# A change to a kernel

A Trainium2 kernel in raw Bass. Each change is traced through the code before it is run; then its result is given, and at the end why.

## The inputs

From the reference program:

~~~python
kernel_name = 'mk_recurrent_d1_jaxref_r4_b70172'
_drawn_inputs = setup_inputs
def setup_inputs(seed: int=0):
    np.random.seed(seed)
    _w = jnp.asarray
    def _L0_attn_setup():
        import jax, jax.numpy as jnp
        import numpy as np
        NUM_HEADS = 16
        key = jax.random.key(seed)
        ks = jax.random.split(key, 11)
        B, S, D = (4, 256, 256)
        M = 128
        hd = D // NUM_HEADS
        s = 0.02
        return {'x': jax.random.normal(ks[0], (B, S, D), jnp.float32), 'Wq': jax.random.normal(ks[1], (D, D), jnp.float32) * s, 'bq': jax.random.normal(ks[2], (D,), jnp.float32) * s, 'Wk': jax.random.normal(ks[3], (D, D), jnp.float32) * s, 'bk': jax.random.normal(ks[4], (D,), jnp.float32) * s, 'Wv': jax.random.normal(ks[5], (D, D), jnp.float32) * s, 'bv': jax.random.normal(ks[6], (D,), jnp.float32) * s, 'Wo': jax.random.normal(ks[7], (D, D), jnp.float32) * s, 'bo': jax.random.normal(ks[8], (D,), jnp.float32) * s, 'rel_k': jax.random.normal(ks[9], (2 * M + 1, hd), jnp.float32), 'rel_v': jax.random.normal(ks[10], (2 * M + 1, hd), jnp.float32)}
    _L0_attn_in = _L0_attn_setup()
    def _L0_ffn_setup():
        import jax, jax.numpy as jnp
        import numpy as np
        D = 256
        H = 1024
        E = 8
        B, N = (2, 512)
        key = jax.random.key(seed)
        ks = jax.random.split(key, 5)
        x = jax.random.normal(ks[0], (B, N, D), dtype=jnp.float32)
        W1 = jax.random.normal(ks[1], (E, D, H), dtype=jnp.float32) / np.sqrt(D)
        W2 = jax.random.normal(ks[2], (E, H, D), dtype=jnp.float32) / np.sqrt(H)
        Wg = jax.random.normal(ks[3], (D, E), dtype=jnp.float32) / np.sqrt(D)
        bg = jax.random.normal(ks[4], (E,), dtype=jnp.float32) * 0.01
        return {'x': x, 'W1': W1, 'W2': W2, 'Wg': Wg, 'bg': bg}
    _L0_ffn_in = _L0_ffn_setup()
    _d = {'L0_attn_x': _L0_attn_in['x'], 'L0_attn_Wq': _L0_attn_in['Wq'], 'L0_attn_bq': _L0_attn_in['bq'], 'L0_attn_Wk': _L0_attn_in['Wk'], 'L0_attn_bk': _L0_attn_in['bk'], 'L0_attn_Wv': _L0_attn_in['Wv'], 'L0_attn_bv': _L0_attn_in['bv'], 'L0_attn_Wo': _L0_attn_in['Wo'], 'L0_attn_bo': _L0_attn_in['bo'], 'L0_attn_rel_k': _L0_attn_in['rel_k'], 'L0_attn_rel_v': _L0_attn_in['rel_v'], 'L0_ffn_W1': _L0_ffn_in['W1'], 'L0_ffn_W2': _L0_ffn_in['W2'], 'L0_ffn_Wg': _L0_ffn_in['Wg'], 'L0_ffn_bg': _L0_ffn_in['bg']}
    _x0 = _d['L0_attn_x']
    _d['L0_attn_x'] = jax.random.normal(jax.random.fold_in(jax.random.key(seed), 1), (2, 2048, 256), dtype=_x0.dtype)
    del _x0
    return _d
def setup_inputs(seed=0):
    import zlib
    import numpy as np
    out = dict(_drawn_inputs(seed))
    spreads = {}
    factors = {'L0_attn_Wq': 4.998,
     'L0_attn_bq': 8.0,
     'L0_attn_Wk': 8.0,
     'L0_attn_bk': 64.0,
     'L0_attn_Wv': 8.0,
     'L0_attn_bv': 25.07,
     'L0_attn_bo': 7.984,
     'L0_attn_rel_k': 4.4,
     'L0_ffn_bg': 7.518}
    for name, (base, spread) in spreads.items():
        noise = np.random.default_rng([zlib.crc32(name.encode()), seed]).standard_normal(out[name].shape)
        drawn = base * np.exp(spread * noise) if base else spread * noise
        out[name] = jnp.asarray(drawn.astype(out[name].dtype))
    for name, factor in factors.items():
        out[name] = (out[name] * factor).astype(out[name].dtype)
    return out
~~~

## The kernel

This version passes the check below. Parts that the changes do not touch are left out, as marked.

~~~python
from contextlib import ExitStack
import concourse.bass as bass
from concourse import mybir
F32 = mybir.dt.float32
BF16 = mybir.dt.bfloat16
I32 = mybir.dt.int32
ALU = mybir.AluOpType
ACT = mybir.ActivationFunctionType
AX_X = mybir.AxisListType.X
P = 128
B, S, D = 2, 2048, 256
HEADS, HD = 16, 16
NBH = HEADS * B
NB = S // P
TILES = B * S // P
DC = D // P
M = 128
NE, FF = 8, 1024
FC = FF // P
XT = TILES + NE - 1
# ... lines 21 to 26 stand in the diff
SHIFTS = 6
ALLROWS = ROWS + SHIFTS
BAND = 3 * P
RELS = 2 * M + 1
WIN = 4 * P
NEARW = 2 * M
CH = 4
CW = S // CH
# ... lines 35 to 42 stand in the diff
    out = []
    for b in blocks:
# ... lines 45 to 49 left out
def wait(eng, sem, value):
    if not (isinstance(value, int) and value <= 0):
        eng.wait_ge(sem, value)
def chain(eng, sem):
    count = [0]
# ... lines 55 to 59 left out
def project(nc, io, dram, con, lg_all):
    CT = 4
# ... lines 62 to 68 left out
    with ExitStack() as ctx:
        def sb(name, shape, dt):
            return ctx.enter_context(nc.sbuf_tensor(name, shape, dt))
        def sem(name):
            return ctx.enter_context(nc.semaphore(name))
# ... lines 74 to 85 left out
        xn = [sb(f"xn{h}", [P, CT, D], F32) for h in range(2)]
# ... lines 87 to 103 left out
        ident_set = sem("ident_set")
# ... lines 105 to 124 left out
        xn_v = dram["xn"].rearrange("(t p) d -> p t d", p=P)
# ... lines 126 to 318 left out
                            mm = nc.tensor.transpose(tp[k % 2][:, d * P:(d + 1) * P], xn[half][:, k, d * P:(d + 1) * P], con["ident"][:, :])
# ... lines 320 to 354 left out
        def sb(name, shape, dt):
            return ctx.enter_context(nc.sbuf_tensor(name, shape, dt))
        def sem(name):
            return ctx.enter_context(nc.semaphore(name))
# ... lines 359 to 362 left out
        before = sb("before", [P, P], BF16)
# ... lines 364 to 370 left out
        base = sb("base", [P, TILES, NE], F32)
# ... lines 372 to 374 left out
        first = sb("first", [P, NE], F32)
# ... lines 376 to 448 left out
def attend(nc, io, dram, con, pos_i, attn):
    with ExitStack() as ctx:
        def sb(name, shape, dt):
            return ctx.enter_context(nc.sbuf_tensor(name, shape, dt))
        def sem(name):
            return ctx.enter_context(nc.semaphore(name))
        def two(name, shape, dt):
            return [sb(f"{name}{i}", shape, dt) for i in range(2)]
        q_front = two("q_front", [ROWS, S], BF16)
        k_front = two("k_front", [ROWS, S], BF16)
        q_back = two("q_back", [ALLROWS, S], BF16)
        k_left = two("k_left", [ALLROWS, S], BF16)
        k_right = two("k_right", [ALLROWS, S], BF16)
# ... lines 462 to 489 stand in the diff
        prel = ctx.enter_context(nc.psum_tensor("prel", [P, 512], F32))
        pband = ctx.enter_context(nc.psum_tensor("pband", [P, 512], F32))
        psmall = ctx.enter_context(nc.psum_tensor("psmall", [P, 512], F32))
        pnear = psmall[:, 0:NEARW]
        prow = psmall[0:SHIFTS, NEARW:512].bitcast(BF16)
        const_in = sem("const_in")
        const_set = sem("const_set")
# ... lines 497 to 500 left out
        v_in = sem("v_in")
        v_built = sem("v_built")
        s1_mm = sem("s1_mm")
        s1_used = sem("s1_used")
        r_mm = sem("r_mm")
        r_evac = sem("r_evac")
        ends_done = sem("ends_done")
        sides_done = sem("sides_done")
        rel_out = [sem(f"rel_out{r}") for r in range(4)]
# ... lines 510 to 521 stand in the diff
        exp_done = sem("exp_done")
        pv_done = sem("pv_done")
        bandT_mm = sem("bandT_mm")
        bandT_evac = sem("bandT_evac")
# ... lines 526 to 533 stand in the diff
        norm_done = sem("norm_done")
        row_in = [sem(f"row_in{i}") for i in range(2)]
        sorted_out = [sem(f"sorted_out{i}") for i in range(2)]
        class Step:
            def __init__(self, hb, off):
                self.dn, self.s = divmod(off, NB)
                self.hb = hb
                self.par = self.dn % 2
                self.head = hb + self.dn // 2
                self.n = hb * 2 + self.dn
                self.r, self.g = divmod(self.s, CH)
                self.valid = not isinstance(hb, int) or 0 <= self.n < NBH
            def count(self, per, more):
                return self.sum(2 * per, self.dn * per + more)
            def count2(self, per, more):
                return self.sum(per, self.dn // 2 * per + more)
            def sum(self, per, more):
                return self.hb * per + more if more else (self.hb - 1) * per + per
        def at_start(hb):
            return isinstance(hb, int) and hb == 0
        def at_end(hb):
            return isinstance(hb, int) and hb == HEADS - 1
        def loop(eng, step):
            for off in range(-NB, 2 * NB):
                step(0, off)
            with eng.Fori(1, HEADS - 1) as hb:
                for off in range(2 * NB):
# ... lines 561 to 573 stand in the diff
                def step(hb, off):
                    if at_start(hb) and off == 1 - NB:
                        sp.dma_start(rv_ends[:, 0, :], io["rel_v"][0, :].partition_broadcast(P)).then_inc(const_in, 16)
                        sp.dma_start(rv_ends[:, 1, :], io["rel_v"][2 * M, :].partition_broadcast(P)).then_inc(const_in, 16)
                        sp.wait_ge(const_set, 1)
                        sp.dma_start(rv_win[:, 0, 0:HD], io["rel_v"][0, :].partition_broadcast(P)).then_inc(const_in, 16)
# ... lines 580 to 586 stand in the diff
                            wait(sp, s1_mm, x.count(64, -64))
                            sp.dma_start(q_front[x.par][:, :], pair_rows(q_tab, x)).then_inc(qf_in[x.par], 16)
                            sp.dma_start(k_front[x.par][:, :], pair_rows(k_tab, x)).then_inc(kf_in[x.par], 16)
                    if off % NB == 2:
                        x = Step(hb, off)
                        if x.valid:
                            wait(sp, st_mm, x.count(64, -64))
# ... lines 594 to 609 stand in the diff
                    x = Step(hb, off + LAG_R - 7)
# ... lines 611 to 617 stand in the diff
                        if r == 0:
                            sp.dma_start(band[x.par][:, 0, P:BAND], sheared(dram["rel"], x.par, 0, 1, WIN, WIN - 1, 2 * P, BAND - P)[:, 0, :]).then_inc(rel_in[x.par][r], 16)
                        if r == 3:
                            sp.dma_start(band[x.par][:, NB - 1, 0:BAND - P], sheared(dram["rel"], x.par, NB - 1, 1, WIN, WIN - 1, P, BAND - P)[:, 0, :]).then_inc(rel_in[x.par][r], 16)
                    z = Step(hb, off - 13)
# ... lines 623 to 626 left out
                    x = Step(hb, off + LAG_R - 3)
                    r = x.r
                    if x.valid:
                        sp.wait_ge(sides_done, x.count(4, r + 1))
# ... lines 631 to 636 stand in the diff
                    return bass.AP(tensor=t.tensor, offset=t.offset + (par * NB + s) * P * width + first,
                                   ap=[[step_p, P], [P * width, count], [1, length]])
                loop(sp, step)
            @block.gpsimd
# ... lines 641 to 663 stand in the diff
                    return nc.gpsimd.tensor_tensor(dst, src, zero[:, :, :], ALU.add)
# ... lines 665 to 678 stand in the diff
                        k = y.count(20, 5 * y.r)
# ... lines 680 to 688 stand in the diff
                        pool.wait_ge(shift_link, k + 1)
                        copied(t[:, :, :, 0], sh[:, :, :]).then_inc(shift_link, 1)
                        pool.wait_ge(shift_link, k + 2)
                        nc.gpsimd.tensor_tensor(sh[:, :, :], sh[:, :, :], t[:, :, :, 0], ALU.subtract).then_inc(shift_link, 1)
                        pool.wait_ge(shift_link, k + 3)
                        copied(t[:, :, :, 1], sh[:, :, :]).then_inc(shift_link, 1)
                        pool.wait_ge(shift_link, k + 4)
# ... lines 696 to 701 stand in the diff
                        ends = rel[x.r % 2][:, :, M:M + RELS:RELS - 1]
                        copied(rel_ends[x.par][:, 4 * x.r:4 * x.r + 4, 0:2], ends).then_inc(ends_done, 1)
# ... lines 704 to 721 stand in the diff
            @block.tensor
            def _(pe):
                def step(hb, off):
                    a = Step(hb, off)
                    t = Step(hb, off - LAG_T)
                    x = Step(hb, off + LAG_R)
# ... lines 728 to 734 stand in the diff
                        if w.valid:
                            wait(pe, winT_evac, w.count(16, w.s + 1))
                        for g in range(CH):
                            mm = nc.tensor.transpose(prow[0:SHIFTS, g * P:(g + 1) * P], shb[y.r % 2][:, g, :], con["ident_bf"][:, :])
# ... lines 739 to 787 stand in the diff
                    for u in range(CH):
                        if a.valid:
                            if a.s == 0 and u == 0:
# ... lines 791 to 826 stand in the diff
                        wait(pe, winT_evac, t.count(16, t.s))
                        if off % CH == 1 and y.valid:
                            pe.wait_ge(rows_copied, y.count(4, y.r + 1))
# ... lines 830 to 846 stand in the diff
                for p in range(2):
                    nc.vector.memset(k_left[p][ROWS:ALLROWS, :], 0.0).then_inc(shift_set, 1)
                    nc.vector.memset(k_right[p][ROWS:ALLROWS, :], 1.0).then_inc(shift_set, 1)
                dve.wait_ge(shift_set, 4)
# ... lines 851 to 867 stand in the diff
                        nc.vector.tensor_tensor(lm[:, :, :], lm[:, :, :], rel_ends[last.par][:, four, :], ALU.add).then_inc(max_link, 1)
# ... lines 869 to 893 stand in the diff
                                    ins = nc.vector.tensor_tensor_reduce(dst, src, dst, 1.0, LOWEST, ALU.add, ALU.max, peak)
# ... lines 895 to 902 stand in the diff
                    if o.s == NB - 1 and o.valid:
                        back = prel[:, :].rearrange("p (r g d) -> p r g d", r=CH, g=CH)
                        rv = rden[:, :].rearrange("p (r g) -> p r g", r=CH)
                        dve.wait_ge(back_mm, o.count(1, 1))
# ... lines 907 to 909 left out
                        nc.vector.tensor_tensor(dst, back[:, :, :, 0:HD], rv.unsqueeze(3).to_broadcast([P, CH, CH, HD]), ALU.mult).then_inc(norm_done, 1)
                loop(dve, step)
# ... lines 912 to 932 stand in the diff
                            before = Step(hb, off + LAG_R - 8)
                            wait(act, rel_out[before.r], before.count(16, 16) if before.valid else 0)
                            wait(act, ends_done, x.count(4, x.r - 1))
# ... lines 936 to 966 stand in the diff
        def sb(name, shape, dt):
            return ctx.enter_context(nc.sbuf_tensor(name, shape, dt))
        def sem(name):
            return ctx.enter_context(nc.semaphore(name))
        def two(name, shape, dt):
            return [sb(f"{name}{i}", shape, dt) for i in range(2)]
# ... lines 973 to 983 left out
        px = ctx.enter_context(nc.psum_tensor("px", [P, 512], F32))
        ph = [ctx.enter_context(nc.psum_tensor(f"ph{i}", [P, 512], F32)) for i in range(2)]
        pt = [ctx.enter_context(nc.psum_tensor(f"pt{i}", [P, 512], F32)) for i in range(2)]
        py = ctx.enter_context(nc.psum_tensor("py", [P, 512], F32))
# ... lines 988 to 1011 left out
        with nc.Block() as block:
            @block.sync
            def _(sp):
# ... lines 1015 to 1046 left out
                        mm = nc.tensor.transpose(pa[h][:, d * P:(d + 1) * P], at[h][:, d * P:(d + 1) * P], con["ident"][:, :])
# ... lines 1048 to 1069 left out
                        mm = nc.tensor.transpose(px[:, d * P:(d + 1) * P], xs[h][:, d * P:(d + 1) * P], con["ident"][:, :])
# ... lines 1071 to 1084 left out
                        mm = nc.tensor.transpose(pt[half][:, k * P:(k + 1) * P], hid[h][:, j * P:(j + 1) * P], con["ident"][:, :])
# ... lines 1086 to 1195 left out
    GROUP = 4
    GROUPS = TILES // GROUP
    with ExitStack() as ctx:
        def sb(name, shape, dt):
            return ctx.enter_context(nc.sbuf_tensor(name, shape, dt))
        def sem(name):
            return ctx.enter_context(nc.semaphore(name))
# ... lines 1203 to 1249 left out
        return nc.dram_tensor(name, shape, dt, kind="Internal").ap()
    dram = dict(
        q_stack=scratch("q_stack", [HEADS, ROWS, B * S], BF16),
        k_stack=scratch("k_stack", [HEADS, ROWS, B * S], BF16),
        v=scratch("v_pairs", [NBH, P, NB, HD], F32),
        rel=scratch("rel_scores", [2, NB, P, WIN], F32),
        band_p=scratch("band_probs", [2, NB, P, BAND], F32),
        xn=scratch("x_norm", [TILES * P, D], F32),
# ... lines 1258 to 1261 left out
        def sb(name, shape, dt):
            return ctx.enter_context(nc.sbuf_tensor(name, shape, dt))
        con = dict(ident=sb("ident", [P, P], F32), ident_bf=sb("ident_bf", [P, P], BF16), rel_k=sb("rel_k", [ROWS, RELS], BF16))
# ... lines 1265 to 1298 left out
~~~

## The check

Each version is built for the chip and then run in the instruction-level simulator with its race detector on. The run must end, and the outputs must be finite and agree with the reference within bounds. A version can fail by a data race, a semaphore race, a deadlock, NaN or inf, wrong values, a read of memory that it has not written, or a refusal by the build. The simulator fills memory that was never written with NaN and refuses most reads of bytes that still belong to an earlier tile.

## Change 1, to the kernel above

~~~diff
--- before.py
+++ after.py
@@ -21,6 +21,7 @@
 EPS = 1e-5
 SCALE = HD ** -0.5
 LOWEST = -3.0e38
+NO_KEY = -1.0e9
 QTERM = (0, 0, 0, 1, 1, 2)
 KTERM = (0, 1, 2, 0, 1, 0)
 ROWS = len(QTERM) * HD
@@ -35,8 +36,6 @@
 LAG_R = 14
 LAG_T = 18
 LAG_O = LAG_T + 5
-def order(s):
-    return s // CH + CH * (s % CH)
 def band_blocks(i):
     return [j for j in (i - 1, i, i + 1) if 0 <= j < NB]
 def runs(blocks):
@@ -462,28 +461,27 @@
         rel = two("rel", [P, CH, WIN], F32)
         band = two("band", [P, NB, BAND], F32)
         pwin = two("pwin", [P, CH, NEARW], F32)
-        band_T = two("band_T", [P, CH, BAND], F32)
-        pwin_T = two("pwin_T", [P, CH, NEARW], F32)
-        clip_T = sb("clip_T", [P, CH, 2, P], F32)
-        clip_mask = sb("clip_mask", [P, 2, P], F32)
-        far_T = two("far_T", [P, CH, CW], F32)
-        v_raw = sb("v_raw", [P, NB, HD], F32)
+        pwin_T = sb("pwin_T", [P, 2, S], F32)
+        clip_T = sb("clip_T", [P, 2 * (NB - 1), P], F32)
+        clip_mask = sb("clip_mask", [P, 2, P], BF16)
+        probs_T = two("probs_T", [P, S], F32)
         v_far = [two(f"v_far{k}", [P, NB, 32], F32) for k in range(2)]
         v_near = two("v_near", [P, NB, 32], F32)
         rv_ends = sb("rv_ends", [P, 2, HD], F32)
         rv_win = sb("rv_win", [P, CH, 32], F32)
-        part = two("part", [P, NB, 3, CH], F32)
+        part = sb("part", [P, NB, 3, CH], F32)
         lm = sb("lm", [P, CH, 3], F32)
         rmax = two("rmax", [P, NB], F32)
-        negm = two("negm", [P, NB], F32)
         rel_ends = two("rel_ends", [P, NB, 3], F32)
         sh = sb("sh", [P, CH, 2], F32)
         shb = two("shb", [P, CH, SHIFTS], BF16)
-        outT = sb("outT", [P, CW], F32)
         rden = sb("rden", [P, NB], F32)
         zero = sb("zero", [P, CH, 2], F32)
-        neg_scale = sb("neg_scale", [P, 1], F32)
-        row = two("row", [P, D], F32)
+        outT = pwin_T[:, 0, S - CW:S]
+        v_raw = pwin_T[:, 1, S - CW:S - CW + NB * HD].rearrange("p (i d) -> p i d", d=HD)
+        GROUP = CH * WIN // D
+        rows = [rel[p][:, :, :].rearrange("p g w -> p (g w)").rearrange("p (t d) -> p t d", d=D) for p in range(2)]
+        FIRST_ROW = 23
         ps1 = [ctx.enter_context(nc.psum_tensor(f"ps1_{i}", [P, 512], F32)) for i in range(2)]
         pst = [ctx.enter_context(nc.psum_tensor(f"pst{i}", [P, 512], F32)) for i in range(2)]
         pout = ctx.enter_context(nc.psum_tensor("pout", [P, 512], F32))
@@ -510,12 +508,11 @@
         rel_in = [[sem(f"rel_in{p}{r}") for r in range(4)] for p in range(2)]
         max_link = sem("max_link")
         rmax_ready = sem("rmax_ready")
-        negm_ready = sem("negm_ready")
         shift_link = sem("shift_link")
         shift_ready = sem("shift_ready")
         rows_tp = sem("rows_tp")
         rows_copied = sem("rows_copied")
-        band_exp = sem("band_exp")
+        band_ready = sem("band_ready")
         prob_out = [sem(f"prob_out{r}") for r in range(4)]
         win_in = [sem(f"win_in{i}") for i in range(2)]
         st_mm = sem("st_mm")
@@ -526,8 +523,8 @@
         winT_mm = sem("winT_mm")
         winT_evac = sem("winT_evac")
         clip_ready = sem("clip_ready")
-        clip_used = sem("clip_used")
-        band_pv = sem("band_pv")
+        near_pv = sem("near_pv")
+        all_pv = sem("all_pv")
         out_evac = sem("out_evac")
         back_mm = sem("back_mm")
         den_ready = sem("den_ready")
@@ -561,13 +558,17 @@
                     step(hb, off)
             for off in range(2 * NB + LAG_O):
                 step(HEADS - 1, off)
-        def far_pieces(j, g):
+        def pieces(j, g, kinds):
             blocks = range(CH * g, CH * g + CH)
-            out = []
-            for right, sel in ((1, [i for i in blocks if i <= j - 2]), (0, [i for i in blocks if i >= j + 2])):
-                if sel:
-                    out.append((right, (sel[0] - CH * g) * P, (sel[-1] + 1 - CH * g) * P))
-            return out
+            sel = dict(left=[i for i in blocks if i >= j + 2], right=[i for i in blocks if i <= j - 2],
+                       near=[i for i in blocks if abs(i - j) <= 1])
+            return [(kind, (sel[kind][0] - CH * g) * P, (sel[kind][-1] + 1 - CH * g) * P) for kind in kinds if sel[kind]]
+        FAR = ("right", "left")
+        ALL = ("near", "right", "left")
+        def near_columns(j):
+            bl = band_blocks(j)
+            return bl[0] * P, (bl[-1] + 1) * P
+        CONSTS = 18
         with nc.Block() as block:
             @block.sync
             def _(sp):
@@ -580,7 +581,7 @@
                         sp.dma_start(rv_win[:, 1, 0:HD], io["rel_v"][0:M, :]).then_inc(const_in, 16)
                         sp.dma_start(rv_win[:, 2, 0:HD], io["rel_v"][M:2 * M, :]).then_inc(const_in, 16)
                         sp.dma_start(rv_win[:, 3, 0:HD], io["rel_v"][2 * M, :].partition_broadcast(P)).then_inc(const_in, 16)
-                        sp.wait_ge(const_set, 22)
+                        sp.wait_ge(const_set, CONSTS + 2)
                     if off % NB == 0:
                         x = Step(hb, off + NB)
                         if x.valid:
@@ -594,16 +595,25 @@
                             sp.dma_start(q_back[x.par][0:ROWS, :], pair_rows(q_tab, x)).then_inc(back_in[x.par], 16)
                             sp.dma_start(k_left[x.par][0:ROWS, :], pair_rows(k_tab, x)).then_inc(back_in[x.par], 16)
                             sp.dma_start(k_right[x.par][0:ROWS, :], pair_rows(k_tab, x)).then_inc(back_in[x.par], 16)
+                    if off % NB == 4:
+                        x = Step(hb, off)
+                        if x.valid:
+                            wait(sp, near_pv, x.count(2, -2))
                             wait(sp, v_built, x.count(1, 0))
-                            sp.dma_start(v_raw[:, :, :], v_tab[x.n]).then_inc(v_in, 16)
-                    if at_end(hb) and off < TILES:
-                        wait(sp, sorted_out[off % 2], 16 * (off // 2))
-                        sp.dma_start(row[off % 2][:, :], dram["xn"][off * P:(off + 1) * P, :]).then_inc(row_in[off % 2], 16)
+                            sp.dma_start(v_raw, v_tab[x.n]).then_inc(v_in, 16)
+                    tok = off - FIRST_ROW + 1
+                    if at_end(hb) and 0 <= tok < TILES and tok % GROUP == 0:
+                        k = tok // GROUP
+                        if k < 2:
+                            sp.wait_ge(rel_out[2 + k], NBH * 16)
+                        else:
+                            sp.wait_ge(sorted_out[k % 2], 16 * GROUP * (k // 2))
+                        sp.dma_start(rows[k % 2], xn_v[:, tok:tok + GROUP, :]).then_inc(row_in[k % 2], 16)
                     if off % CH != 1:
                         return
                     y = Step(hb, off - 9)
                     if y.valid:
-                        sp.wait_ge(band_exp, y.count(16, 4 * y.r + 4))
+                        sp.wait_ge(band_ready, y.count(16, 4 * y.r + 4))
                         wait(sp, win_in[y.r % 2], y.count(32, 16 * (y.r // 2 + 1) - 32))
                         sp.dma_start(dram["band_p"][y.par, 4 * y.r:4 * y.r + 4].rearrange("s p w -> p s w"),
                                      band[y.par][:, 4 * y.r:4 * y.r + 4, :]).then_inc(prob_out[y.r], 16)
@@ -611,7 +621,7 @@
                     r = x.r
                     if x.valid:
                         sp.wait_ge(rel_out[r], x.count(16, 16))
-                        wait(sp, bandT_mm, x.count(16, 4 * r + 4 - 32))
+                        wait(sp, bandT_mm, x.count(16, min(4 * r + 5, NB) - 32))
                         wait(sp, prob_out[r], x.count(16, -16))
                         s0, s1 = 4 * r + (r == 0), 4 * r + 4 - (r == 3)
                         sp.dma_start(band[x.par][:, s0:s1, :], sheared(dram["rel"], x.par, s0, s1 - s0, WIN, WIN - 1, P, BAND)).then_inc(rel_in[x.par][r], 16)
@@ -631,6 +641,7 @@
                         wait(sp, rel_in[x.par][r], x.count2(32 if r in (0, 3) else 16, 0))
                         sp.dma_start(dram["rel"][x.par, 4 * r:4 * r + 4].rearrange("s p w -> p s w"), rel[r % 2][:, :, :]).then_inc(rel_out[r], 16)
                 q_tab, k_tab, v_tab = dram["q_stack"], dram["k_stack"], dram["v"]
+                xn_v = dram["xn"].rearrange("(t p) d -> p t d", p=P)
                 def pair_rows(t, x):
                     return t[x.head, :, x.par * S:(x.par + 1) * S]
                 def sheared(t, par, s, count, width, step_p, first, length):
@@ -641,23 +652,22 @@
             def _(pool):
                 pool.memset(rv_win[:, :, :], 0.0).then_inc(const_set, 1)
                 pool.memset(zero[:, :, :], 0.0).then_inc(const_set, 1)
+                pool.memset(part[:, :, :, :], LOWEST).then_inc(const_set, 1)
                 for p in range(2):
                     pool.memset(rel_ends[p][:, :, :], 0.0).then_inc(const_set, 1)
                     pool.memset(rel[p][:, :, 0:1], 0.0).then_inc(const_set, 1)
-                    pool.memset(part[p][:, :, :, :], LOWEST).then_inc(const_set, 1)
-                    pool.memset(band[p][:, 0, 0:P], 0.0).then_inc(const_set, 1)
-                    pool.memset(band[p][:, NB - 1, BAND - P:BAND], 0.0).then_inc(const_set, 1)
+                    pool.memset(band[p][:, 0, 0:P], NO_KEY).then_inc(const_set, 1)
+                    pool.memset(band[p][:, NB - 1, BAND - P:BAND], NO_KEY).then_inc(const_set, 1)
                     for v in (v_far[0][p], v_far[1][p], v_near[p]):
                         pool.memset(v[:, :, HD:HD + 1], 1.0)
                         pool.memset(v[:, :, HD + 1:32], 0.0).then_inc(const_set, 1)
                 pool.memset(clip_mask[:, :, :], 1.0).then_inc(const_set, 1)
-                pool.memset(neg_scale[:, :], -SCALE).then_inc(const_set, 1)
-                pool.wait_ge(const_set, 20)
-                pool.affine_select(out=clip_mask[:, 0, :], in_=clip_mask[:, 0, :], compare_op=ALU.is_gt, fill=0.0, base=0,
+                pool.wait_ge(const_set, CONSTS)
+                pool.affine_select(out=clip_mask[:, 1, :], in_=clip_mask[:, 1, :], compare_op=ALU.is_gt, fill=0.0, base=0,
                                    pattern=[[1, P]], channel_multiplier=-1).then_inc(const_set, 1)
-                pool.affine_select(out=clip_mask[:, 1, :], in_=clip_mask[:, 1, :], compare_op=ALU.is_ge, fill=0.0, base=0,
+                pool.affine_select(out=clip_mask[:, 0, :], in_=clip_mask[:, 0, :], compare_op=ALU.is_ge, fill=0.0, base=0,
                                    pattern=[[-1, P]], channel_multiplier=1).then_inc(const_set, 1)
-                pool.wait_ge(const_set, 22)
+                pool.wait_ge(const_set, CONSTS + 2)
                 pool.wait_ge(const_in, 16 * 6)
                 zero_sides = zero[:, :, :].unsqueeze(3).to_broadcast([P, CH, 2, M - 1])
                 def copied(dst, src):
@@ -665,14 +675,14 @@
                 def step(hb, off):
                     w = Step(hb, off - LAG_T - 1)
                     if w.valid:
-                        bi = order(w.s)
-                        k0, k1 = int(bi == 0), 2 - int(bi == NB - 1)
-                        pool.wait_ge(bandT_evac, w.count(16, w.s + 1))
-                        if w.g == 0:
-                            wait(pool, clip_used, w.count(4, w.r))
-                        nc.gpsimd.tensor_tensor(clip_T[:, w.g, k0:k1, :],
-                                                band_T[w.r % 2][:, w.g, :].rearrange("p (b c) -> p b c", b=3)[:, 2 * k0:2 * k1 - 1:2, :],
-                                                clip_mask[:, k0:k1, :], ALU.mult).then_inc(clip_ready, 1)
+                        j = w.s
+                        k0, k1 = int(j == 0), 2 - int(j == NB - 1)
+                        pool.wait_ge(bandT_evac, w.count(16, j + 1))
+                        if j == 0:
+                            wait(pool, all_pv, w.count(1, 0))
+                        to = clip_T[:, j - 1 + NB * k0:j + NB * (k1 - 1):NB, :]
+                        of = probs_T[j % 2][:, :].rearrange("p (i c) -> p i c", c=P)[:, j - 1 + 2 * k0:j + 2 * (k1 - 1):2, :]
+                        nc.gpsimd.tensor_tensor(to, of, clip_mask[:, k0:k1, :], ALU.mult).then_inc(clip_ready, 1)
                     y = Step(hb, off - 4)
                     if off % CH == 0 and y.valid:
                         g = y.count(4, y.r)
@@ -680,9 +690,6 @@
                         four = slice(4 * y.r, 4 * y.r + 4)
                         t = shb[y.r % 2][:, :, :].rearrange("p g (k t) -> p g k t", k=2)
                         pool.wait_ge(rmax_ready, g + 1)
-                        wait(pool, band_exp, y.count(16, 4 * y.r + 4 - 32))
-                        nc.gpsimd.tensor_tensor(negm[y.par][:, four], rmax[y.par][:, four], neg_scale[:, 0:1].to_broadcast([P, CH]),
-                                                ALU.mult).then_inc(negm_ready, 1)
                         wait(pool, rows_tp, y.count(4, y.r - 1))
                         nc.gpsimd.tensor_tensor(sh[:, :, :], rel_ends[y.par][:, four, 0:2],
                                                 rmax[y.par][:, four].unsqueeze(2).to_broadcast([P, CH, 2]), ALU.subtract).then_inc(shift_link, 1)
@@ -696,6 +703,10 @@
                         nc.gpsimd.tensor_tensor(sh[:, :, :], sh[:, :, :], t[:, :, :, 1], ALU.subtract).then_inc(shift_link, 1)
                         pool.wait_ge(shift_link, k + 5)
                         copied(t[:, :, :, 2], sh[:, :, :]).then_inc(shift_ready, 1)
+                        for i in range(4 * y.r, 4 * y.r + 4):
+                            bl = band_blocks(i)
+                            s = band[y.par][:, i, (bl[0] - i + 1) * P:(bl[-1] - i + 2) * P]
+                            nc.gpsimd.tensor_scalar(s, s, rmax[y.par][:, i:i + 1], None, ALU.subtract).then_inc(band_ready, 1)
                     x = Step(hb, off + LAG_R - 3)
                     if off % CH == 1 and x.valid:
                         pool.wait_ge(r_evac, x.count(16, 4 * x.r + 4))
@@ -704,18 +715,19 @@
                         sides = rel[x.r % 2][:, :, :].rearrange("p g (b w) -> p g b w", w=M)[:, :, 0:4:3, 1:M]
                         nc.gpsimd.tensor_tensor(sides, ends.unsqueeze(3).to_broadcast([P, CH, 2, M - 1]), zero_sides, ALU.add).then_inc(sides_done, 1)
                     z = Step(hb, off)
-                    if off % NB == 7 and z.valid:
+                    if off % NB == 9 and z.valid:
                         pool.wait_ge(v_in, z.count(16, 16))
-                        wait(pool, band_pv, z.count(4, -4))
+                        wait(pool, all_pv, z.count(1, -1))
                         for k in range(2):
-                            nc.gpsimd.tensor_tensor(v_far[k][z.par][:, :, 0:HD], v_raw[:, :, :],
+                            nc.gpsimd.tensor_tensor(v_far[k][z.par][:, :, 0:HD], v_raw,
                                                     rv_ends[:, k, :].unsqueeze(1).to_broadcast([P, NB, HD]), ALU.add)
-                        nc.gpsimd.tensor_copy(v_near[z.par][:, :, 0:HD], v_raw[:, :, :]).then_inc(v_built, 1)
-                    tok = off - 1
+                        nc.gpsimd.tensor_copy(v_near[z.par][:, :, 0:HD], v_raw).then_inc(v_built, 1)
+                    tok = off - FIRST_ROW
                     if at_end(hb) and 0 <= tok < TILES:
-                        pool.wait_ge(row_in[tok % 2], 16 * (tok // 2 + 1))
+                        k, slot = divmod(tok, GROUP)
+                        pool.wait_ge(row_in[k % 2], 16 * (k // 2 + 1))
                         pool.indirect_dma_start(out=dram["xs"][:, :], out_offset=bass.IndirectOffsetOnAxis(ap=pos_i[:, tok:tok + 1], axis=0),
-                                                in_=row[tok % 2][:, :], in_offset=None).then_inc(sorted_out[tok % 2], 16)
+                                                in_=rows[k % 2][:, slot, :], in_offset=None).then_inc(sorted_out[k % 2], 16)
                 loop(pool, step)
                 for h in range(2):
                     pool.wait_ge(sorted_out[h], 16 * TILES // 2)
@@ -728,7 +740,7 @@
                     w = Step(hb, off - LAG_T - 1)
                     y = Step(hb, off - 5)
                     o = Step(hb, off - LAG_O)
-                    i = order(a.s)
+                    ended = Step(hb, off - LAG_T - 2)
                     def shift_rows():
                         pe.wait_ge(shift_ready, y.count(4, y.r + 1))
                         wait(pe, rows_copied, y.count(4, y.r))
@@ -739,49 +751,43 @@
                         mm.then_inc(rows_tp, 1)
                     def turn_back():
                         pe.wait_ge(out_evac, o.count(1, 1))
+                        wait(pe, norm_done, o.count(1, 0))
                         wait(pe, r_evac, x.count(16, x.s + 1) if x.valid else NBH * 16)
                         for r in range(CH):
-                            mm = nc.tensor.transpose(prel[:, r * P:(r + 1) * P], outT[:, r * P:(r + 1) * P], con["ident"][:, :])
+                            mm = nc.tensor.transpose(prel[:, r * P:(r + 1) * P], pwin_T[:, 0, S - CW + r * P:S - CW + (r + 1) * P], con["ident"][:, :])
                         mm.then_inc(back_mm, 1)
-                    def weighted(r, g, values, probs, last=False):
-                        return nc.tensor.matmul(pout[32 * g:32 * g + 32, r * P:(r + 1) * P], values, probs, start=False, stop=last,
-                                                skip_group_check=True)
-                    def clipped_values(r):
-                        pe.wait_ge(clip_ready, w.count(16, 4 * r + 4))
-                        for k in range(2):
-                            for g in range(CH):
-                                if 0 <= CH * g + r + 2 * k - 1 < NB:
-                                    mm = weighted(r, g, rv_win[:, 3 * k, :], clip_T[:, g, k, :])
-                        mm.then_inc(clip_used, 1)
-                    def band_values(r, parts):
-                        for b in parts:
-                            for g in range(CH):
-                                j = CH * g + r + b - 1
-                                if 0 <= j < NB:
-                                    weighted(r, g, v_near[w.par][:, j, :], band_T[r % 2][:, g, b * P:(b + 1) * P])
-                    def near_values(r):
-                        pe.wait_ge(winT_evac, w.count(16, 4 * r + 4))
-                        for b in range(2):
-                            for g in range(CH):
-                                mm = weighted(r, g, rv_win[:, 1 + b, :], pwin_T[r % 2][:, g, b * P:(b + 1) * P], last=(r == CH - 1 and b == 1))
-                        mm.then_inc(band_pv, 1)
-                    def far_values():
+                    def weighted(g, c0, c1, values, probs, first=False):
+                        return nc.tensor.matmul(pout[32 * g:32 * g + 32, c0:c1], values, probs, start=first, stop=False, skip_group_check=True)
+                    def clipped_values(kind, n):
+                        for g in range(CH):
+                            i0, i1 = max(CH * g, kind), min(CH * g + CH, NB - 1 + kind)
+                            first = (NB - 2) * kind
+                            mm = weighted(g, (i0 - CH * g) * P, (i1 - CH * g) * P, rv_win[:, 3 - 3 * kind, :],
+                                          clip_T[:, first + i0:first + i1, :].rearrange("p i c -> p (i c)"))
+                        return mm
+                    def near_values(b):
+                        for g in range(CH):
+                            mm = weighted(g, 0, CW, rv_win[:, 1 + b, :], pwin_T[:, b, g * CW:(g + 1) * CW])
+                        return mm
+                    def key_values():
                         if w.s == 0:
                             pe.wait_ge(v_built, w.count(1, 1))
                             wait(pe, out_evac, w.count(1, 0))
                         pe.wait_ge(exp_done, w.count(64, 4 * w.s + 4))
-                        for nth in range(2):
+                        pe.wait_ge(bandT_evac, w.count(16, w.s + 1))
+                        values = dict(near=v_near[w.par], right=v_far[1][w.par], left=v_far[0][w.par])
+                        for nth in range(3):
                             for g in range(CH):
-                                pieces = far_pieces(w.s, g)
-                                if nth < len(pieces):
-                                    right, c0, c1 = pieces[nth]
-                                    mm = nc.tensor.matmul(pout[32 * g:32 * g + 32, c0:c1], v_far[right][w.par][:, w.s, :], far_T[w.s % 2][:, g, c0:c1],
-                                                          start=(w.s == 0 and nth == 0), stop=False, skip_group_check=True)
+                                ps = pieces(w.s, g, ALL)
+                                if nth < len(ps):
+                                    kind, c0, c1 = ps[nth]
+                                    mm = weighted(g, c0, c1, values[kind][:, w.s, :], probs_T[w.s % 2][:, g * CW + c0:g * CW + c1],
+                                                  first=(w.s == 0 and nth == 0))
                         mm.then_inc(pv_done, 1)
                     if t.valid and t.s == 0:
                         if at_start(hb) and t.n == 0:
                             pe.wait_ge(shift_set, 8)
-                            pe.wait_ge(const_set, 22)
+                            pe.wait_ge(const_set, CONSTS + 2)
                             pe.wait_ge(const_in, 16 * 6)
                         pe.wait_ge(back_in[t.par], t.count2(48, 48))
                         pe.wait_ge(rows_copied, t.count(4, 4))
@@ -791,36 +797,41 @@
                                 pe.wait_ge(qf_in[a.par], a.count2(16, 16))
                                 pe.wait_ge(kf_in[a.par], a.count2(16, 16))
                             wait(pe, s1_used, a.count(64, 4 * a.s + u - 1))
-                            nc.tensor.matmul(ps1[u % 2][:, :], q_front[a.par][:, i * P:(i + 1) * P], k_front[a.par][:, u * CW:(u + 1) * CW],
+                            nc.tensor.matmul(ps1[u % 2][:, :], q_front[a.par][:, a.s * P:(a.s + 1) * P], k_front[a.par][:, u * CW:(u + 1) * CW],
                                              start=True, stop=True).then_inc(s1_mm, 1)
                         if t.valid:
                             wait(pe, exp_done, t.count(64, 4 * t.s + u - 1))
-                            for right, c0, c1 in far_pieces(t.s, u):
-                                k = (k_right if right else k_left)[t.par]
+                            for kind, c0, c1 in pieces(t.s, u, FAR):
+                                k = dict(right=k_right, left=k_left)[kind][t.par]
                                 mm = nc.tensor.matmul(pst[u % 2][:, c0:c1], k[:, t.s * P:(t.s + 1) * P], q_back[t.par][:, u * CW + c0:u * CW + c1],
                                                       start=True, stop=True)
                             mm.then_inc(st_mm, 1)
-                        if u == 1 and w.valid:
-                            far_values()
+                        if u == 0 and ended.s == NB - 1 and ended.valid:
+                            pe.wait_ge(clip_ready, ended.count(16, 16))
+                            clipped_values(0, ended.n).then_inc(all_pv, 1)
                         if u == 1 and x.valid:
                             if x.s == 0:
                                 pe.wait_ge(qf_in[x.par], x.count2(16, 16))
                             wait(pe, r_evac, x.count(16, x.s))
                             if t.s == LAG_O - LAG_T:
                                 wait(pe, norm_done, t.count(1, 0))
-                            xi = order(x.s)
-                            nc.tensor.matmul(prel[:, 0:RELS], q_front[x.par][:, xi * P:(xi + 1) * P], con["rel_k"][:, :], start=True, stop=True).then_inc(r_mm, 1)
+                            nc.tensor.matmul(prel[:, 0:RELS], q_front[x.par][:, x.s * P:(x.s + 1) * P], con["rel_k"][:, :], start=True, stop=True).then_inc(r_mm, 1)
                         if u == 1 and off % CH == 1 and y.valid:
                             shift_rows()
+                        if u == (2 if w.s == 0 else 1) and w.valid:
+                            key_values()
+                        if u >= 2 and w.s == NB - 1 and w.valid:
+                            pe.wait_ge(winT_evac, w.count(16, 16))
+                            near_values(u - 2).then_inc(near_pv, 1)
                         if u == 2 and o.s == NB - 1 and o.valid:
                             turn_back()
                     if t.valid:
-                        bi = order(t.s)
-                        pe.wait_ge(band_exp, t.count(16, t.s + 1))
+                        bl = band_blocks(t.s)
+                        pe.wait_ge(band_ready, t.count(16, bl[-1] + 1))
                         wait(pe, bandT_evac, t.count(16, t.s))
-                        for j in band_blocks(bi):
-                            b = j - bi + 1
-                            mm = nc.tensor.transpose(pband[:, b * P:(b + 1) * P], band[t.par][:, t.s, b * P:(b + 1) * P], con["ident"][:, :])
+                        for i in bl:
+                            b = t.s - i + 1
+                            mm = nc.tensor.transpose(pband[:, (i - t.s + 1) * P:(i - t.s + 2) * P], band[t.par][:, i, b * P:(b + 1) * P], con["ident"][:, :])
                         mm.then_inc(bandT_mm, 1)
                         if t.g == 0:
                             pe.wait_ge(win_in[t.r % 2], t.count(32, 16 * (t.r // 2 + 1)))
@@ -830,17 +841,9 @@
                         for b in range(2):
                             mm = nc.tensor.transpose(pnear[:, b * P:(b + 1) * P], pwin[t.r % 2][:, t.g, b * P:(b + 1) * P], con["ident"][:, :])
                         mm.then_inc(winT_mm, 1)
-                    if w.valid:
-                        if w.g == CH - 1:
-                            clipped_values(w.r)
-                            if w.r == CH - 1:
-                                band_values(w.r, (0, 1, 2))
-                                near_values(w.r)
-                        elif w.r > 0:
-                            if w.g < 2:
-                                band_values(w.r - 1, ((0, 1), (2,))[w.g])
-                            else:
-                                near_values(w.r - 1)
+                    if w.s == NB - 1 and w.valid:
+                        pe.wait_ge(clip_ready, w.count(16, 15))
+                        clipped_values(1, w.n)
                 loop(pe, step)
             @block.vector
             def _(dve):
@@ -851,17 +854,16 @@
                 for p in range(2):
                     nc.vector.memset(k_left[p][ROWS:ROWS + 3, :], 1.0).then_inc(shift_set, 1)
                     nc.vector.memset(k_right[p][ROWS:ROWS + 3, :], 0.0).then_inc(shift_set, 1)
-                dve.wait_ge(const_set, 22)
+                dve.wait_ge(const_set, CONSTS + 2)
                 def step(hb, off):
                     a = Step(hb, off)
-                    i = order(a.s)
-                    w = Step(hb, off - LAG_T - 1)
+                    i = a.s
                     last = Step(hb, off - 1)
                     four = slice(4 * last.r, 4 * last.r + 4)
                     links = last.count(8, 2 * last.r)
                     def piece_maxima():
                         dve.wait_ge(s1_used, last.count(64, 16 * last.r + 16))
-                        nc.vector.tensor_reduce(lm[:, :, :], part[last.par][:, four, :, :], AX_X, ALU.max).then_inc(max_link, 1)
+                        nc.vector.tensor_reduce(lm[:, :, :], part[:, four, :, :], AX_X, ALU.max).then_inc(max_link, 1)
                     def add_relative():
                         dve.wait_ge(max_link, links + 1)
                         dve.wait_ge(ends_done, last.count(4, last.r + 1))
@@ -869,25 +871,20 @@
                     def row_maxima():
                         dve.wait_ge(max_link, links + 2)
                         wait(dve, shift_ready, last.count(4, last.r + 1 - 8))
+                        wait(dve, band_ready, last.count(16, 4 * last.r + 4 - 32))
                         nc.vector.tensor_reduce(rmax[last.par][:, four], lm[:, :, :], AX_X, ALU.max).then_inc(rmax_ready, 1)
                     maxima = (piece_maxima, add_relative, row_maxima)
-                    def near():
-                        dve.wait_ge(winT_mm, w.count(16, w.s + 1))
-                        if w.g == 0:
-                            wait(dve, band_pv, w.count(4, w.r - 1))
-                        nc.vector.tensor_copy(pwin_T[w.r % 2][:, w.g, :], pnear[:, :]).then_inc(winT_evac, 1)
                     for u in range(CH):
                         if a.valid and a.g == 0 and u == 0:
                             dve.wait_ge(rel_in[a.par][a.r], a.count2(32 if a.r in (0, 3) else 16, 32 if a.r in (0, 3) else 16))
                         if a.valid:
                             dve.wait_ge(s1_mm, a.count(64, 4 * a.s + u + 1))
                             blocks = range(CH * u, CH * u + CH)
-                            pieces = [(0, [j for j in blocks if j <= i - 2]), (1, [j for j in blocks if j >= i + 2]),
-                                      (2, [j for j in blocks if abs(j - i) <= 1])]
-                            pieces = [(kind, sel) for kind, sel in pieces if sel]
-                            for kind, sel in pieces:
+                            parts = [(0, [j for j in blocks if j <= i - 2]), (1, [j for j in blocks if j >= i + 2]),
+                                     (2, [j for j in blocks if abs(j - i) <= 1])]
+                            for kind, sel in [(kind, sel) for kind, sel in parts if sel]:
                                 src = ps1[u % 2][:, (sel[0] - CH * u) * P:(sel[-1] + 1 - CH * u) * P]
-                                peak = part[a.par][:, a.s, kind, u:u + 1]
+                                peak = part[:, a.s, kind, u:u + 1]
                                 if kind == 2:
                                     b = sel[0] - i + 1
                                     dst = band[a.par][:, a.s, b * P:(b + len(sel)) * P]
@@ -895,8 +892,6 @@
                                 else:
                                     ins = nc.vector.tensor_reduce(peak, src, AX_X, ALU.max)
                             ins.then_inc(s1_used, 1)
-                        if u == 0 and w.valid:
-                            near()
                         if last.valid and last.g == CH - 1 and u < 3:
                             maxima[u]()
                     o = Step(hb, off - LAG_O)
@@ -912,21 +907,29 @@
             @block.scalar
             def _(act):
                 def step(hb, off):
-                    e = Step(hb, off - LAG_T - 1 - NB)
+                    ended = Step(hb, off - LAG_T - 2)
                     x = Step(hb, off + LAG_R)
                     t = Step(hb, off - LAG_T)
                     y = Step(hb, off - 5)
                     w = Step(hb, off - LAG_T - 1)
                     def finished():
-                        act.wait_ge(band_pv, e.count(4, 4))
-                        nc.scalar.activation(outT[:, :], pout[:, :], ACT.Copy).then_inc(out_evac, 1)
-                    def turned():
-                        bl = band_blocks(order(w.s))
-                        c0, c1 = (bl[0] - order(w.s) + 1) * P, (bl[-1] - order(w.s) + 2) * P
+                        act.wait_ge(all_pv, ended.count(1, 1))
+                        nc.scalar.activation(outT, pout[:, :], ACT.Copy).then_inc(out_evac, 1)
+                    def near_keys():
+                        c0, c1 = near_columns(w.s)
+                        b0 = (w.s - 1) * P
                         act.wait_ge(bandT_mm, w.count(16, w.s + 1))
-                        if w.g == 0:
-                            wait(act, band_pv, w.count(4, w.r - 1))
-                        nc.scalar.activation(band_T[w.r % 2][:, w.g, c0:c1], pband[:, c0:c1], ACT.Copy).then_inc(bandT_evac, 1)
+                        nc.scalar.activation(probs_T[w.s % 2][:, c0:c1], pband[:, c0 - b0:c1 - b0], ACT.Exp, scale=SCALE).then_inc(bandT_evac, 1)
+                    def window():
+                        act.wait_ge(winT_mm, w.count(16, w.s + 1))
+                        if w.s == 0:
+                            wait(act, near_pv, w.count(2, 0))
+                        if w.s == NB - CH:
+                            wait(act, back_mm, w.count(1, 0))
+                            if Step(hb, off - LAG_T - 1 + NB).valid:
+                                act.wait_ge(v_built, w.count(1, 2))
+                        nc.scalar.activation(pwin_T[:, :, w.s * P:(w.s + 1) * P], pnear.rearrange("p (b c) -> p b c", b=2),
+                                             ACT.Exp, scale=SCALE).then_inc(winT_evac, 1)
                     def relative():
                         act.wait_ge(r_mm, x.count(16, x.s + 1))
                         if x.g == 0:
@@ -936,31 +939,25 @@
                         nc.scalar.activation(rel[x.r % 2][:, x.g, M:M + RELS], prel[:, 0:RELS], ACT.Copy).then_inc(r_evac, 1)
                     def shift_rows():
                         act.wait_ge(rows_tp, y.count(4, y.r + 1))
-                        rows = q_back[y.par][ROWS:ALLROWS, :].rearrange("k (g r c) -> k g r c", g=CH, r=CH)[:, :, y.r, :]
-                        nc.scalar.activation(rows, prow.rearrange("k (g c) -> k g c", g=CH), ACT.Copy).then_inc(rows_copied, 1)
-                    if e.s == 0 and e.valid:
-                        finished()
+                        nc.scalar.activation(q_back[y.par][ROWS:ALLROWS, y.r * CW:(y.r + 1) * CW], prow, ACT.Copy).then_inc(rows_copied, 1)
+                    if w.valid:
+                        near_keys()
+                        window()
                     if t.valid:
                         wait(act, pv_done, t.count(16, t.s - 1))
+                        wait(act, clip_ready, t.count(16, t.s - 1))
                     for u in range(CH):
                         if t.valid:
                             act.wait_ge(st_mm, t.count(64, 4 * t.s + u + 1))
-                            for _, c0, c1 in far_pieces(t.s, u):
-                                ins = nc.scalar.activation(far_T[t.s % 2][:, u, c0:c1], pst[u % 2][:, c0:c1], ACT.Exp, scale=SCALE)
+                            for _, c0, c1 in pieces(t.s, u, FAR):
+                                ins = nc.scalar.activation(probs_T[t.s % 2][:, u * CW + c0:u * CW + c1], pst[u % 2][:, c0:c1], ACT.Exp, scale=SCALE)
                             ins.then_inc(exp_done, 1)
-                        if u == 1 and w.valid:
-                            turned()
+                        if u == 0 and ended.s == NB - 1 and ended.valid:
+                            finished()
                         if u == 1 and x.valid:
                             relative()
                         if u == 1 and off % CH == 1 and y.valid:
                             shift_rows()
-                    if y.valid:
-                        bl = band_blocks(order(y.s))
-                        c0, c1 = (bl[0] - order(y.s) + 1) * P, (bl[-1] - order(y.s) + 2) * P
-                        if y.g == 0:
-                            act.wait_ge(negm_ready, y.count(4, y.r + 1))
-                        nc.scalar.activation(band[y.par][:, y.s, c0:c1], band[y.par][:, y.s, c0:c1], ACT.Exp,
-                                             bias=negm[y.par][:, y.s:y.s + 1], scale=SCALE).then_inc(band_exp, 1)
                 loop(act, step)
 def experts(nc, io, dram, con, attn, expert_i):
     with ExitStack() as ctx:
~~~

### Trace

1. Hunks in order.
- Constants: `NO_KEY` added, `order` dropped.
- Allocations: `pwin_T` [P,2,S], `clip_T` of 30 blocks, bf16 `clip_mask`, `probs_T` pair, single `part`. `outT` and `v_raw` become views of `pwin_T`, and `rows` a view of `rel`.
- Semaphores: `band_ready`, `near_pv`, `all_pv` replace `band_exp`, `band_pv`, `clip_used`, `negm_ready`.
- Helpers: `pieces`, `near_columns`, `CONSTS`.
- SP: `v_raw` load moves to off%16==4, row loads take eight tiles, and the `bandT_mm` target changes.
- Pool: memset count, swapped masks, clip from `probs_T`, band subtract, later `v_built`, grouped scatter.
- PE: key-major values, transposes by key block, `pout` order.
- DVE: single `part`, window copy removed. ACT: Exp out of `pband` and `pnear`, `finished` one step after the head.

2. Constants. Pool increments: `rv_win`, `zero`, `part` = 3; per p `rel_ends`, `rel`, two `band`, three v = 7, so 14; `clip_mask` 1. The sum is 18 = `CONSTS`, and the two selects give 20 = `CONSTS + 2`. No waiter asks for more.

3. Clip indices. For j=7: `to` = 6:23:16, giving 6 and 22; `of` = 6:9:2, giving 6 and 8. For j=0: 15:16:16 and block 1. For j=15: 14 alone, from block 14. For j=14: 13 and 29, the last of 30. Plane 0 holds query i at index i (0..14), plane 1 at 14+i (15..29). `clipped_values(1)` has `first`=14 and starts at i=1, so it reads 15..; kind 0 ends at i=15 exclusive. Key minus query for kind 0 is 128+p-c, clipped when p>=c, matching the `is_ge` select on plane 0 and `rv_win` 3. Kind 1 is -128+p-c, beyond the window when c>p, matching plane 1 and `rv_win` 0.

4. Does `pout` lose a partial sum? The Trainium skill's PSUM page says a first matmul clears the bits of the whole bank in the written quadrants. At w.s=0, g=0: near covers blocks 0,1 with start, then left covers 2,3 without, landing on cleared bits. For g=1..3 the only piece is left, all four blocks, nth=0, start. Each quadrant gets exactly one start, before everything else. Every column is written before `finished` reads all 512. A group never has more than two pieces and always has at least one, so `mm` always exists.

5. Who protects `pout` between heads? `clipped_values(0)` runs at u=0 of the w.s=0 step, then increments `all_pv`. ACT waits for it and increments `out_evac`; `key_values` at u=2 does `wait(pe, out_evac, w.count(1, 0))`. Can this lock? ACT reaches `finished` after its u=0 exponential, whose `st_mm` PE issued before the clip matmuls. PE's u=1 and u=2 score matmuls need only exponentials already possible. It advances.

6. `probs_T` reuse. Before far writes for t.s=2 ACT waits `pv_done` and `clip_ready` at t.s-1=1, so key 0's readers are finished. `near_keys` for that key comes a step later on ACT, behind the same waits. For t.s=0 the target is the previous head's 15, its key 14 included. Readers: `key_values` waits `exp_done` 4s+4 and `bandT_evac` s+1; Pool waits `bandT_evac` j+1. Both are satisfied at the start of ACT's same step.

7. Band flow. Pool subtracts `rmax` from four rows after `rmax_ready`, which DVE gives after `s1_used` covers the rows. PE for t.s=5 waits `band_ready` 7 and transposes rows 4,5,6 at b=2,1,0 into pband 0,1,2; `near_keys` reads c0-b0 = 0 to 384. At s=0, c0=0 and b0=-128 give 128..384, the part written. Overwrite: row group r of head n-2 is last read by key 4r+4, and SP asks `min(4 * r + 5, NB) - 32`. `prob_out` covers the DMA reader. `rmax` reuse has a `band_ready` wait at -32 and the `shift_ready` one.
The padding holds -1e9, which times 0.25 exponentiates to 0. Valid scores less the row maximum stay at or below 0, so no overflow arises.

8. Does `v_raw` collide with window data? Head n loads at off=16n+4 after `near_pv` >= 2(n-1), meaning heads through n-2 have finished their near matmuls. Head n-1 writes these columns at s=12 only after `v_built` w.count(1,2) = n+1, that is, after Pool has consumed head n. Pool builds at 16n+9 and the window falls at 16n+15. Pool's `all_pv` target n-1 is reached at 16n+3. For the last head the `.valid` test drops the wait, and no load follows.

9. Does `outT` collide? It is plane 0, while `v_raw` is plane 1. `finished` follows `all_pv`, behind the near matmuls in PE order. The next head's s=12 window waits `back_mm` w.count(1,0). `turn_back` is at head step +38, that window at +47. Columns r*P in quadrant g are still block 4g+r, as the DVE rearrange expects.

10. PSUM banks. `pnear` and `prow` share `psmall`. ACT now reads both; PE's `shift_rows` waits `winT_evac` w.s+1, and its next transposes wait `rows_copied`. For `prel`, DVE's read is fenced by `norm_done` at t.s=5, while `turn_back` waits `r_evac` first. No two engines meet in one bank.

11. Shared `part`. Each (s, kind, u) is written or left at LOWEST identically for every head. The reduce of a group precedes the next head's writes on DVE, with waits on `max_link` in between.

12. Rows in `rel`. `GROUP` = 4*512/256 = 8. Pool tok runs 0..31 at off 23..54, and the loop ends at 54. SP loads at off 22, 30, 38, 46. k=0 needs `rel_out[2]` = 512, the last use of rel[0], issued at off 13; k=1 needs `rel_out[3]`, issued at off 17. Those DMAs followed `sides_done`, itself after the ends copy on Pool. k=2 needs `sorted_out[0]` = 128, which only tokens 0..7 can supply. Final totals 256 = 16*32//2. `row_in` never has two loads in flight for one half.

13. Shift rows. `q_back[..., y.r * CW:(y.r + 1) * CW]` takes `prow` of 512 bf16 columns in natural order, matching row blocks 4r..4r+3. The group-3 copy is at off 17, before t.s=0 at 18.

14. Space. Removed: 12288+8192+4096+1024+16384+1024+1536+128+2048+4+2048 = 48772 bytes. Added: 16384+15360+512+16384+768 = 49408. Growth is 636 bytes. The printed buffers of `attend` come to 177808; `con` adds 1282. If `attn` is a resident fp32 [P, 32, 256] buffer, 32768 more gives 211858 of about 212992. The remaining outer allocations are left out, so the margin cannot be closed.

15. Operand rules. Pool touches no PSUM: `probs_T`, `clip_mask`, `clip_T`, `band` and `rmax`, among its operands, are in SBUF. ACT writes fp32 into SBUF. The bf16 mask holds 0 and 1 exactly; the Trainium skill names no dtype match for such Pool inputs.

16. Weighing. No printed ordering or index breaks. The riskiest new access is `v_raw` inside `pwin_T`, closed by `act.wait_ge(v_built, w.count(1, 2))` together with SP's `near_pv` wait. The remaining doubt is the 636-byte growth near the SBUF limit. The forecast is a pass.

Verdict before the run: it passes the check (chance of passing: 82 in 100).

### Result

The version passed the check. It also gave the right result on a Trainium2 chip.

## Why change 1 passed

A near version failed with a data race:

~~~text
PsumBankConflict: PSUM bank conflict (core 0): PE WRITE(prel) and the earlier DVE READ(prel) both use PSUM bank 5, partitions 0-31, and nothing orders them: the earlier instruction is DVE instruction #4173 and engine PE is only synchronized with DVE instructions through #4171.
Prior Instruction I-12463 : DVE TensorTensor wait:S[den_ready]>=31 out=[dt.float32@attn_set+7680:[[8192, 128], [16, 4], [64, 4], [1, 16]]] in=[dt.float32@prel_set:[[512, 128], [32, 16], [1, 16]], dt.float32@rden_set:[[16, 128], [1, 16], [0, 16]]] op=AluOpType.mult  update:S[norm_done]++1
[cut]
~~~

From that version to this one:

~~~diff
--- before.py
+++ after.py
@@ -752,4 +752,5 @@
                     def turn_back():
                         pe.wait_ge(out_evac, o.count(1, 1))
+                        wait(pe, norm_done, o.count(1, 0))
                         wait(pe, r_evac, x.count(16, x.s + 1) if x.valid else NBH * 16)
                         for r in range(CH):
~~~

The likeliest break was the last write of `prel`. `turn_back` for head 31 overwrites the bank from which DVE reads head 30's result. The line `wait(pe, norm_done, o.count(1, 0))` asks for 2*15+1 = 31, exactly the increment of that read.

The other fence, `if t.s == LAG_O - LAG_T`, sits under `x.valid`. Head 31 has t.s=5 at off 39, where off+14 = 53 is past the last head, so it is skipped. Until off 32 DVE still works on scores and maxima that PE waits for. Head 30's read comes at off 38, after them.

The near version lacks only that line. Its message names PE's write and DVE's read of `prel`, the latter waiting `S[den_ready]>=31`, with PE synchronized through #4171 and the read at #4173. That #4171 is the last `row_maxima` is likely.

The starting kernel also lacked the line. There DVE's `near()` incremented `winT_evac` through off 50, and `near_values` waited for it before the last `turn_back`. The change moved that increment to ACT, removing the protection.

The deciding rule, that a TensorE write and a VectorE read in one bank and quadrant must be ordered, is in the PSUM skill page and the message.

The trace in hindsight. The forecast was right, but the deciding bank check in step 10 rested on the wrong fence. Step 10: "DVE's read is fenced by `norm_done` at t.s=5, while `turn_back` waits `r_evac` first" is false for the last `turn_back`. That fence needs `x.valid`, and `r_evac` is ACT's increment; the wait on `norm_done` >= 31 in `turn_back` is what orders it. Step 16 named `v_raw`, not this bank, as the riskiest access. Step 15: "ACT writes fp32 into SBUF" omits the rewritten `q_back` copy, which writes BF16.

The counts in steps 2, 3, 8, 12 and 14 recompute as stated. Step 14's total rested on left-out allocations; the pass settles that the buffers fit.

To carry over. When an evacuation moves from one engine to another, list the waits that ordered the old engine's other PSUM reads through it. Then check the last iterations, where a fence under a validity test is skipped.
